# Ordering of the scalar engine's one-hot construction for the hot-table lookups in a fused DLRM tower kernel

A Trainium2 kernel in raw Bass, reviewed for correctness before it was run.

## The reference

~~~python
import numpy as np
import jax
import jax.numpy as jnp
def _softmax(x, axis=-1):
    return jax.nn.softmax(x, axis=axis)
def _gelu(x):
    return jax.nn.gelu(x, approximate=True)
def _silu(x):
    return jax.nn.silu(x)
def _sigmoid(x):
    return jax.nn.sigmoid(x)
def _layernorm(x, axis=-1, eps=1e-05):
    m = jnp.mean(x, axis=axis, keepdims=True)
    v = jnp.var(x, axis=axis, keepdims=True)
    return (x - m) / jnp.sqrt(v + eps)
def _scatter_add(tgt, idx, src, axis=0):
    return tgt.at[idx].add(src)
def _segment_sum(src, seg, n):
    return jax.ops.segment_sum(src, seg, n)
kernel_name = 'mk_dlrm_tower_d1_rec_r8_dc2d2c'
def setup_inputs(seed: int=0):
    np.random.seed(seed)
    _w = jnp.asarray
    def _rec_inputs():
        import jax
        import jax.numpy as jnp
        _tk = jax.random.key(seed)
        ids = jnp.stack([jax.random.randint(jax.random.fold_in(_tk, 200 + f), (512,), 0, v, jnp.int32) for f, v in enumerate([1250, 125000, 1250, 1250, 1000, 1250, 1250, 1000, 1000, 1250, 1250, 1000, 1000, 12500, 1250, 1000, 1250, 1250, 1250, 12500, 1000, 1000, 1000, 12500, 1250, 1000])], axis=1)
        tbl_0 = 0.05 * jax.random.normal(jax.random.fold_in(_tk, 500 + 0), (1250, 128), jnp.float32)
        tbl_1 = 0.05 * jax.random.normal(jax.random.fold_in(_tk, 500 + 1), (125000, 128), jnp.float32)
        tbl_2 = 0.05 * jax.random.normal(jax.random.fold_in(_tk, 500 + 2), (1250, 128), jnp.float32)
        tbl_3 = 0.05 * jax.random.normal(jax.random.fold_in(_tk, 500 + 3), (1250, 128), jnp.float32)
        tbl_4 = 0.05 * jax.random.normal(jax.random.fold_in(_tk, 500 + 4), (1000, 128), jnp.float32)
        tbl_5 = 0.05 * jax.random.normal(jax.random.fold_in(_tk, 500 + 5), (1250, 128), jnp.float32)
        tbl_6 = 0.05 * jax.random.normal(jax.random.fold_in(_tk, 500 + 6), (1250, 128), jnp.float32)
        tbl_7 = 0.05 * jax.random.normal(jax.random.fold_in(_tk, 500 + 7), (1000, 128), jnp.float32)
        tbl_8 = 0.05 * jax.random.normal(jax.random.fold_in(_tk, 500 + 8), (1000, 128), jnp.float32)
        tbl_9 = 0.05 * jax.random.normal(jax.random.fold_in(_tk, 500 + 9), (1250, 128), jnp.float32)
        tbl_10 = 0.05 * jax.random.normal(jax.random.fold_in(_tk, 500 + 10), (1250, 128), jnp.float32)
        tbl_11 = 0.05 * jax.random.normal(jax.random.fold_in(_tk, 500 + 11), (1000, 128), jnp.float32)
        tbl_12 = 0.05 * jax.random.normal(jax.random.fold_in(_tk, 500 + 12), (1000, 128), jnp.float32)
        tbl_13 = 0.05 * jax.random.normal(jax.random.fold_in(_tk, 500 + 13), (12500, 128), jnp.float32)
        tbl_14 = 0.05 * jax.random.normal(jax.random.fold_in(_tk, 500 + 14), (1250, 128), jnp.float32)
        tbl_15 = 0.05 * jax.random.normal(jax.random.fold_in(_tk, 500 + 15), (1000, 128), jnp.float32)
        tbl_16 = 0.05 * jax.random.normal(jax.random.fold_in(_tk, 500 + 16), (1250, 128), jnp.float32)
        tbl_17 = 0.05 * jax.random.normal(jax.random.fold_in(_tk, 500 + 17), (1250, 128), jnp.float32)
        tbl_18 = 0.05 * jax.random.normal(jax.random.fold_in(_tk, 500 + 18), (1250, 128), jnp.float32)
        tbl_19 = 0.05 * jax.random.normal(jax.random.fold_in(_tk, 500 + 19), (12500, 128), jnp.float32)
        tbl_20 = 0.05 * jax.random.normal(jax.random.fold_in(_tk, 500 + 20), (1000, 128), jnp.float32)
        tbl_21 = 0.05 * jax.random.normal(jax.random.fold_in(_tk, 500 + 21), (1000, 128), jnp.float32)
        tbl_22 = 0.05 * jax.random.normal(jax.random.fold_in(_tk, 500 + 22), (1000, 128), jnp.float32)
        tbl_23 = 0.05 * jax.random.normal(jax.random.fold_in(_tk, 500 + 23), (12500, 128), jnp.float32)
        tbl_24 = 0.05 * jax.random.normal(jax.random.fold_in(_tk, 500 + 24), (1250, 128), jnp.float32)
        tbl_25 = 0.05 * jax.random.normal(jax.random.fold_in(_tk, 500 + 25), (1000, 128), jnp.float32)
        _rk = jax.random.fold_in(_tk, 7)
        r_dense = -0.000520686 + 1.00062 * jax.random.normal(jax.random.fold_in(_rk, 101), (512, 128), jnp.float32)
        W_top1 = 0.0456912 * jax.random.normal(jax.random.fold_in(_tk, 801), (479, 512), jnp.float32)
        W_top2 = 0.0441942 * jax.random.normal(jax.random.fold_in(_tk, 802), (512, 256), jnp.float32)
        W_top3 = 0.0625 * jax.random.normal(jax.random.fold_in(_tk, 803), (256, 1), jnp.float32)
        b_top1 = jnp.zeros((512,), jnp.float32)
        b_top2 = jnp.zeros((256,), jnp.float32)
        return (r_dense, ids, tbl_0, tbl_1, tbl_2, tbl_3, tbl_4, tbl_5, tbl_6, tbl_7, tbl_8, tbl_9, tbl_10, tbl_11, tbl_12, tbl_13, tbl_14, tbl_15, tbl_16, tbl_17, tbl_18, tbl_19, tbl_20, tbl_21, tbl_22, tbl_23, tbl_24, tbl_25, W_top1, b_top1, W_top2, b_top2, W_top3)
    r_dense, ids, tbl_0, tbl_1, tbl_2, tbl_3, tbl_4, tbl_5, tbl_6, tbl_7, tbl_8, tbl_9, tbl_10, tbl_11, tbl_12, tbl_13, tbl_14, tbl_15, tbl_16, tbl_17, tbl_18, tbl_19, tbl_20, tbl_21, tbl_22, tbl_23, tbl_24, tbl_25, W_top1, b_top1, W_top2, b_top2, W_top3 = _rec_inputs()
    def _L0_rec_setup():
        import jax, jax.numpy as jnp
        import numpy as np
        B, NUM_EMBS, D = (2048, 26, 128)
        key = jax.random.key(seed)
        k1, k2 = jax.random.split(key)
        dense = jax.random.normal(k1, (B, D), dtype=jnp.float32)
        embs = jax.random.normal(k2, (B, NUM_EMBS, D), dtype=jnp.float32)
        return {'dense': dense, 'embs': embs}
    _L0_rec_all = _L0_rec_setup()
    _L0_rec_in = {k: v for k, v in _L0_rec_all.items() if k in ()}
    del _L0_rec_all
    return {'r_dense': r_dense, 'ids': ids, 'tbl_0': tbl_0, 'tbl_1': tbl_1, 'tbl_2': tbl_2, 'tbl_3': tbl_3, 'tbl_4': tbl_4, 'tbl_5': tbl_5, 'tbl_6': tbl_6, 'tbl_7': tbl_7, 'tbl_8': tbl_8, 'tbl_9': tbl_9, 'tbl_10': tbl_10, 'tbl_11': tbl_11, 'tbl_12': tbl_12, 'tbl_13': tbl_13, 'tbl_14': tbl_14, 'tbl_15': tbl_15, 'tbl_16': tbl_16, 'tbl_17': tbl_17, 'tbl_18': tbl_18, 'tbl_19': tbl_19, 'tbl_20': tbl_20, 'tbl_21': tbl_21, 'tbl_22': tbl_22, 'tbl_23': tbl_23, 'tbl_24': tbl_24, 'tbl_25': tbl_25, 'W_top1': W_top1, 'b_top1': b_top1, 'W_top2': W_top2, 'b_top2': b_top2, 'W_top3': W_top3}
def reference(r_dense, ids, tbl_0, tbl_1, tbl_2, tbl_3, tbl_4, tbl_5, tbl_6, tbl_7, tbl_8, tbl_9, tbl_10, tbl_11, tbl_12, tbl_13, tbl_14, tbl_15, tbl_16, tbl_17, tbl_18, tbl_19, tbl_20, tbl_21, tbl_22, tbl_23, tbl_24, tbl_25, W_top1, b_top1, W_top2, b_top2, W_top3):
    import jax
    import jax.numpy as jnp
    def _L0_rec_ref(dense, embs):
        import jax, jax.numpy as jnp
        import numpy as np
        B, NUM_EMBS, D = (2048, 26, 128)
        T = jnp.concatenate([dense[:, None, :], embs], axis=1)
        N = T.shape[1]
        Z = jnp.einsum('bnd,bmd->bnm', T, T)
        iu0, iu1 = jnp.triu_indices(N, k=1)
        return Z[:, iu0, iu1]
    e = jnp.stack([tbl_0[ids[:, 0]], tbl_1[ids[:, 1]], tbl_2[ids[:, 2]], tbl_3[ids[:, 3]], tbl_4[ids[:, 4]], tbl_5[ids[:, 5]], tbl_6[ids[:, 6]], tbl_7[ids[:, 7]], tbl_8[ids[:, 8]], tbl_9[ids[:, 9]], tbl_10[ids[:, 10]], tbl_11[ids[:, 11]], tbl_12[ids[:, 12]], tbl_13[ids[:, 13]], tbl_14[ids[:, 14]], tbl_15[ids[:, 15]], tbl_16[ids[:, 16]], tbl_17[ids[:, 17]], tbl_18[ids[:, 18]], tbl_19[ids[:, 19]], tbl_20[ids[:, 20]], tbl_21[ids[:, 21]], tbl_22[ids[:, 22]], tbl_23[ids[:, 23]], tbl_24[ids[:, 24]], tbl_25[ids[:, 25]]], axis=1)
    z = _L0_rec_ref(r_dense, e)
    z = z.reshape(z.shape[0], -1)
    h = jnp.concatenate([z, r_dense], axis=1)
    h = jnp.maximum(h @ W_top1 + b_top1, 0.0)
    h = jnp.maximum(h @ W_top2 + b_top2, 0.0)
    y = h @ W_top3
    return y
_drawn_inputs = setup_inputs
def setup_inputs(seed=0):
    import zlib
    import numpy as np
    out = dict(_drawn_inputs(seed))
    spreads = {'b_top1': (0.0, 0.1), 'b_top2': (0.0, 0.1)}
    factors = {}
    for name, (base, spread) in spreads.items():
        noise = np.random.default_rng([zlib.crc32(name.encode()), seed]).standard_normal(out[name].shape)
        drawn = base * np.exp(spread * noise) if base else spread * noise
        out[name] = jnp.asarray(drawn.astype(out[name].dtype))
    for name, factor in factors.items():
        out[name] = (out[name] * factor).astype(out[name].dtype)
    return out
~~~

## The kernel before

This version failed with a data race:

~~~text
RaceCondition: Single-core race (core 0)
WRITE(distance) without proper synchronization with prior op READ(distance) which is Activation instruction #8, but this WRITE is only synchronized with Activation instructions through #7.
Prior Instruction I-985 : ACT Activation wait:S[distance_ready]>=1 out=[dt.float32r@onehot_set+3072:[[8192, 125], [1, 512]]] in=[dt.float32@distance_set:[[1024, 125], [1, 512]], 1, -1, 0] func=ActivationFunctionType.Relu  update:S[onehot_act]++1
Current Instruction I-993 : ACT Activation wait:S[hot_rows_in]>=16 out=[dt.float32@distance_set:[[1024, 125], [1, 512]]] in=[dt.int32@hot_ids_sb_set+512:[[2048, 125], [1, 512]], dt.float32@hot_rows_sb_set+6:[[8, 125], [1, 1]], -1, 0] func=ActivationFunctionType.Abs  update:S[distance_ready]++1
~~~

~~~python
from contextlib import ExitStack
import concourse.bass as bass
from concourse import mybir
VOCABS = [1250, 125000, 1250, 1250, 1000, 1250, 1250, 1000, 1000, 1250, 1250, 1000, 1000, 12500, 1250, 1000,
          1250, 1250, 1250, 12500, 1000, 1000, 1000, 12500, 1250, 1000]
P = 128
B = 512
F = len(VOCABS)
HOT = [4, 7, 8, 11]
GATHERED = [f for f in range(F) if f not in HOT]
NH, NG = len(HOT), len(GATHERED)
KD = 6
V = F + 1
KH = 8
HP = VOCABS[HOT[0]] // KH
HALF = 64
TILE = 2 * HALF
TILES = B // TILE
HALVES = B // HALF
CHUNKS = HALF * NG // P
PIECES = 4
PS = HALF // PIECES
GROUP = 4
GROUPS = PS // GROUP
QUAD = 32
SLOTS = (F + 3) // 4
H1, H2 = 512, 256
N1, N2 = H1 // P, H2 // P
BANK = 512
def program(nc, table, ids, row_base, dense_t, hot_table, hot_ids, hot_rows, w1_pairs, w1_dense, b1, w2, b2, w3, y):
    f32, f32r, i32, u32 = mybir.dt.float32, mybir.dt.float32r, mybir.dt.int32, mybir.dt.uint32
    ALU = mybir.AluOpType
    ACT = mybir.ActivationFunctionType
    with ExitStack() as ctx:
        def sb(name, shape, dt=f32):
            return ctx.enter_context(nc.sbuf_tensor(name, shape, dt))
        def ps(name, shape):
            return ctx.enter_context(nc.psum_tensor(name, shape, f32))
        def sem(name):
            return ctx.enter_context(nc.semaphore(name))
        ids_sb = sb("ids_sb", [P, HALVES, CHUNKS], i32)
        base_sb = sb("base_sb", [P, CHUNKS], i32)
        all_rows = sb("all_rows", [P, HALVES, CHUNKS], i32)
        rows = sb("rows", [P, 2, CHUNKS], i32)
        gathered = sb("gathered", [P, 2, CHUNKS, P])
        ident = sb("ident", [P, P])
        hot_sb = sb("hot_sb", [HP, NH, KH, P])
        hot_high = sb("hot_high", [HP, NH, KH, P], f32r)
        hot_low = sb("hot_low", [HP, NH, KH, P], f32r)
        hot_ids_sb = sb("hot_ids_sb", [HP, NH, B], i32)
        hot_rows_sb = sb("hot_rows_sb", [HP, KH])
        onehot = sb("onehot", [HP, 2, KH, B], f32r)
        distance = sb("distance", [HP, KH - KD, B])
        extra = sb("extra", [P, NH + 1, B])
        vecs = sb("vecs", [P, 2, HALF, QUAD])
        pairs = sb("pairs", [P, SLOTS, TILE])
        w1p_sb = sb("w1p_sb", [P, SLOTS, H1])
        w1d_sb = sb("w1d_sb", [P, H1])
        b1_sb = sb("b1_sb", [P, N1])
        w2_sb = sb("w2_sb", [P, N1, H2])
        b2_sb = sb("b2_sb", [P, N2])
        w3_sb = sb("w3_sb", [P, N2])
        h1_sb = sb("h1_sb", [P, N1, TILE])
        h2_sb = sb("h2_sb", [P, N2, TILE])
        y_sb = sb("y_sb", [1, B])
        turned = ps("turned", [P, PIECES, BANK])
        dots = ps("dots", [P, 2, GROUPS, P])
        spare = ps("spare", [P, 2, BANK])
        h1_ps = [spare[:, i // 2, i % 2 * TILE:(i % 2 + 1) * TILE] for i in range(N1)]
        h2_ps = [spare[:, o, 2 * TILE:3 * TILE] for o in range(N2)]
        y_ps = spare[0:1, 0, 3 * TILE:4 * TILE]
        hot_ids_ps = [dots[0:HP, i, :, :].rearrange("p g c -> p (g c)") for i in range(2)]
        ids_in = sem("ids_in")
        base_in = sem("base_in")
        dense_in = sem("dense_in")
        hot_in = [sem(f"hot_in{f}") for f in range(NH)]
        hot_ids_in = [sem(f"hot_ids_in{f}") for f in range(NH)]
        hot_rows_in = sem("hot_rows_in")
        w1_in = sem("w1_in")
        w2_in = sem("w2_in")
        ident_zero = sem("ident_zero")
        ident_ready = sem("ident_ready")
        half_begun = sem("half_begun")
        rows_found = sem("rows_found")
        rows_ready = sem("rows_ready")
        landed = [sem(f"landed{c}") for c in range(2 * CHUNKS)]
        ids_ready = sem("ids_ready")
        high_ready = sem("high_ready")
        low_ready = sem("low_ready")
        onehot_dve = sem("onehot_dve")
        distance_ready = sem("distance_ready")
        onehot_act = sem("onehot_act")
        found_ready = sem("found_ready")
        found_out = sem("found_out")
        turned_ready = sem("turned_ready")
        vecs_dve = sem("vecs_dve")
        vecs_act = sem("vecs_act")
        extra_cols = sem("extra_cols")
        dots_ready = sem("dots_ready")
        pad_zero = sem("pad_zero")
        pairs_dve = sem("pairs_dve")
        pairs_act = sem("pairs_act")
        h1_low = sem("h1_low")
        pairs_free = sem("pairs_free")
        h1_dve = sem("h1_dve")
        h1_act = sem("h1_act")
        h2_sum = sem("h2_sum")
        h2_dve = sem("h2_dve")
        h2_act = sem("h2_act")
        y_sum = sem("y_sum")
        y_out = sem("y_out")
        stored = sem("stored")
        def piece_parts(k):
            lo, hi = k * PS * NG, (k + 1) * PS * NG
            whole, some = [], []
            for c in range(lo // P, -(-hi // P)):
                a, b = max(lo - c * P, 0), min(hi - c * P, P)
                if (a, b) == (0, P):
                    whole.append((c, a, b, c * P - lo))
                    continue
                if a == QUAD and b > 2 * QUAD:
                    some.append((c, a, 2 * QUAD, c * P + a - lo))
                    a = 2 * QUAD
                some.append((c, a, b, c * P + a - lo))
            return whole, some
        def evacuate(copy, m):
            half, k = divmod(m, PIECES)
            src = turned[:, k, 0:PS * NG].rearrange("p (s f) -> p s f", f=NG)
            return copy(vecs[:, half, k * PS:(k + 1) * PS, 0:NG], src)
        def spread(copy, m, quads):
            for j in quads:
                for q in range(4):
                    n = (F - q + 3) // 4
                    s0 = m * PS + j
                    cols = dots[QUAD * j:QUAD * j + F, m % 2, :, V * j + 1 + q:V * j + 1 + q + 4 * (n - 1) + 1:4]
                    dst = pairs[QUAD * q:QUAD * q + F, 0:n, s0:s0 + PS - GROUP + 1:GROUP]
                    last = copy(dst, cols.rearrange("p g t -> p t g"))
            return last
        block = ctx.enter_context(nc.Block())
        @block.sync
        def _(sp):
            def hot_ids_load(f):
                sp.dma_start(hot_ids_sb[:, f, :], hot_ids[f:f + 1, :].to_broadcast([HP, B])
                             ).then_inc(hot_ids_in[f], 16)
            sp.dma_start(ids_sb[:, :, :], ids).then_inc(ids_in, 16)
            for f in range(NH):
                sp.dma_start(hot_sb[:, f, :, :], hot_table[:, f, :, :]).then_inc(hot_in[f], 16)
                if f + 1 < NH:
                    hot_ids_load(f + 1)
            sp.dma_start(extra[:, NH, :], dense_t).then_inc(dense_in, 16)
            sp.dma_start(w1p_sb[:, :, :], w1_pairs).then_inc(w1_in, 16)
            sp.dma_start(w1d_sb[:, :], w1_dense).then_inc(w1_in, 16)
            sp.dma_start(w2_sb[:, :, :], w2).then_inc(w2_in, 16)
            sp.dma_start(b1_sb[:, :], b1).then_inc(w2_in, 16)
            sp.dma_start(b2_sb[:, :], b2).then_inc(w2_in, 16)
            sp.dma_start(w3_sb[:, :], w3).then_inc(w2_in, 16)
            sp.wait_ge(rows_found, 1)
            for h in range(2, HALVES):
                sp.wait_ge(turned_ready, 4 * h - 4)
                sp.wait_ge(rows_ready, 16 * (h - 1))
                sp.dma_start(rows[:, h % 2, :], all_rows[:, h, :]).then_inc(rows_ready, 16)
            sp.wait_ge(y_out, TILES + 1)
            sp.dma_start(y, y_sb[:, :]).then_inc(stored, 16)
            sp.wait_ge(stored, 16)
        @block.gpsimd
        def _(pool):
            nc.gpsimd.memset(ident[:, :], 0.0).then_inc(ident_zero, 1)
            pool.wait_ge(ident_zero, 1)
            nc.gpsimd.affine_select(out=ident[:, :], in_=ident[:, :], compare_op=ALU.not_equal, fill=1.0,
                                    base=0, pattern=[[-1, P]], channel_multiplier=1).then_inc(ident_ready, 1)
            nc.gpsimd.memset(vecs[:, :, :, V:QUAD], 0.0).then_inc(pad_zero, 1)
            nc.gpsimd.memset(pairs[:, :, :], 0.0).then_inc(pairs_free, 1)
            def gather(half):
                for c in range(CHUNKS):
                    nc.gpsimd.indirect_dma_start(
                        gathered[:, half, c, :], None, table,
                        bass.IndirectOffsetOnAxis(rows[:, half, c:c + 1].bitcast(u32), 0),
                    ).then_inc(landed[half * CHUNKS + c], 16)
            pool.wait_ge(rows_ready, 16)
            gather(0)
            gather(1)
            with pool.Fori(1, TILES) as t:
                for half in range(2):
                    pool.wait_ge(rows_ready, 32 * t + 16 * half)
                    pool.sem_inc(half_begun, 1)
                    gather(half)
        @block.tensor
        def _(pe):
            def look_up(f):
                if f >= 2:
                    pe.wait_ge(found_out, f - 1)
                for part in (hot_high, hot_low):
                    if part is hot_high:
                        pe.wait_ge(high_ready, f + 1)
                    else:
                        pe.wait_ge(low_ready, f + 1)
                    for k in range(KH):
                        if part is hot_high and k in (0, KD // 2):
                            pe.wait_ge(onehot_dve, 2 * f + (1 if k == 0 else 2))
                        if part is hot_high and k >= KD:
                            pe.wait_ge(onehot_act, (KH - KD) * f + k - KD + 1)
                        last = nc.tensor.matmul(spare[:, f % 2, :], part[:, f, k, :], onehot[:, f % 2, k, :],
                                                start=k == 0 and part is hot_high,
                                                stop=k == KH - 1 and part is hot_low)
                last.then_inc(found_ready, 1)
            def transposes(t, m):
                half, k = divmod(m, PIECES)
                def one(c, a, b, col):
                    return nc.tensor.transpose(turned[:, k, col:col + b - a], gathered[a:b, half, c, :],
                                               ident[a:b, a:b])
                whole, some = piece_parts(k)
                for part in some[:1] + some[-1:] + whole:
                    pe.wait_ge(landed[half * CHUNKS + part[0]], 16 * t + 16)
                    if part in whole:
                        one(*part)
                for part in some:
                    last = one(*part)
                last.then_inc(turned_ready, 1)
            def dot_products(t, m):
                pe.wait_ge((vecs_dve, vecs_act)[m % 2], 4 * t + m // 2 + 1)
                if m >= 2:
                    pe.wait_ge(pairs_dve, 8 * t + m - 1)
                    pe.wait_ge(pairs_act, 8 * t + m - 1)
                half, k = divmod(m, PIECES)
                for g in range(GROUPS):
                    at = k * PS + g * GROUP
                    group = vecs[:, half, at:at + GROUP, :]
                    last = nc.tensor.matmul(dots[:, m % 2, g, 0:GROUP * V], group.rearrange("p s v -> p (s v)"),
                                            group[:, :, 0:V], start=True, stop=True)
                last.then_inc(dots_ready, 1)
            def mlp(t, between=lambda m: None):
                dense = extra[:, NH, bass.ds(t * TILE, TILE)]
                def dense_share(i):
                    nc.tensor.matmul(h1_ps[i], w1d_sb[:, i * P:(i + 1) * P], dense, start=True, stop=False)
                pe.wait_ge(y_out, t + 1)
                dense_share(0)
                dense_share(2)
                pe.wait_ge(pairs_dve, 8 * t + 8)
                pe.wait_ge(pairs_act, 8 * t + 8)
                for i in range(N1):
                    if i % 2:
                        dense_share(i)
                    for s in range(SLOTS):
                        last = nc.tensor.matmul(h1_ps[i], w1p_sb[:, s, i * P:(i + 1) * P], pairs[:, s, :],
                                                start=False, stop=s == SLOTS - 1)
                    if i % 2:
                        last.then_inc((h1_low, pairs_free)[i // 2], 1)
                between(2)
                pe.wait_ge(h1_dve, t + 1)
                pe.wait_ge(h1_act, t + 1)
                for o in range(N2):
                    for i in range(N1):
                        last = nc.tensor.matmul(h2_ps[o], w2_sb[:, i, o * P:(o + 1) * P],
                                                h1_sb[:, i, :], start=i == 0, stop=i == N1 - 1)
                    last.then_inc(h2_sum, 1)
                between(3)
                pe.wait_ge(h2_dve, t + 1)
                pe.wait_ge(h2_act, t + 1)
                for o in range(N2):
                    last = nc.tensor.matmul(y_ps, w3_sb[:, o:o + 1], h2_sb[:, o, :],
                                            start=o == 0, stop=o == N2 - 1)
                last.then_inc(y_sum, 1)
            pe.wait_ge(ident_ready, 1)
            look_up(0)
            look_up(1)
            for m in range(PIECES):
                transposes(0, m)
            look_up(2)
            look_up(3)
            pe.wait_ge(pad_zero, 1)
            pe.wait_ge(found_out, NH)
            pe.wait_ge(w1_in, 32)
            pe.wait_ge(w2_in, 64)
            with pe.Fori(0, TILES - 1) as t:
                pe.wait_ge(extra_cols, t + 1)
                for m in range(2 * PIECES):
                    if 4 <= m + 2 < 8:
                        transposes(t, m + 2)
                    if m + 2 >= 8:
                        transposes(t + 1, m + 2 - 8)
                    dot_products(t, m)
                mlp(t, lambda m: transposes(t + 1, m))
            t = TILES - 1
            pe.wait_ge(extra_cols, t + 1)
            for m in range(2 * PIECES):
                if 4 <= m + 2 < 7:
                    transposes(t, m + 2)
                if m == 6:
                    transposes(t, 7)
                dot_products(t, m)
            mlp(t)
        @block.vector
        def _(dve):
            copy = nc.vector.tensor_copy
            def vectors(t, m):
                dve.wait_ge(turned_ready, 8 * t + m + 1)
                evacuate(copy, m).then_inc(vecs_dve, 1)
            def products(t, m):
                dve.wait_ge(dots_ready, 8 * t + m + 1)
                spread(copy, m, (0, 1)).then_inc(pairs_dve, 1)
            def mlp(t, last_tile=False):
                dve.wait_ge(h1_low, t + 1)
                for i in (0, 1):
                    last = nc.vector.tensor_scalar(h1_sb[:, i, :], h1_ps[i], b1_sb[:, i:i + 1], 0.0,
                                                   ALU.add, ALU.max)
                last.then_inc(h1_dve, 1)
                if not last_tile:
                    vectors(t + 1, 2)
                dve.wait_ge(h2_sum, N2 * t + 1)
                nc.vector.tensor_scalar(h2_sb[:, 0, :], h2_ps[0], b2_sb[:, 0:1], 0.0,
                                        ALU.add, ALU.max).then_inc(h2_dve, 1)
                dve.wait_ge(y_sum, t + 1)
                copy(y_sb[0:1, bass.ds(t * TILE, TILE)], y_ps).then_inc(y_out, 1)
            def look_up(f):
                dve.wait_ge(ids_ready, f + 1)
                if f >= 2:
                    dve.wait_ge(found_ready, f - 1)
                n = KD // 2
                for k in (0, n):
                    nc.vector.tensor_tensor(
                        onehot[:, f % 2, k:k + n, :], hot_ids_ps[f % 2].unsqueeze(1).to_broadcast([HP, n, B]),
                        hot_rows_sb[:, k:k + n].unsqueeze(2).to_broadcast([HP, n, B]), ALU.is_equal,
                    ).then_inc(onehot_dve, 1)
                dve.wait_ge(high_ready, f + 1)
                nc.vector.tensor_tensor(hot_low[:, f, :, :], hot_sb[:, f, :, :], hot_high[:, f, :, :].bitcast(f32),
                                        ALU.subtract).then_inc(low_ready, 1)
            nc.vector.memset(y_sb[:, :], 0.0).then_inc(y_out, 1)
            dve.wait_ge(ids_in, 16)
            dve.wait_ge(base_in, 16)
            base_all = base_sb[:, :].unsqueeze(1).to_broadcast([P, HALVES, CHUNKS])
            nc.vector.tensor_tensor(rows[:, :, :], ids_sb[:, 0:2, :], base_all[:, 0:2, :],
                                    ALU.add).then_inc(rows_ready, 16)
            nc.vector.tensor_tensor(all_rows[:, :, :], ids_sb[:, :, :], base_all, ALU.add).then_inc(rows_found, 1)
            dve.wait_ge(hot_rows_in, 16)
            look_up(0)
            look_up(1)
            look_up(2)
            vectors(0, 0)
            vectors(0, 2)
            look_up(3)
            dve.wait_ge(w2_in, 64)
            with dve.Fori(0, TILES - 1) as t:
                dve.wait_ge(pairs_free, t + 1)
                products(t, 0)
                products(t, 1)
                vectors(t, 4)
                products(t, 2)
                products(t, 3)
                vectors(t, 6)
                products(t, 4)
                products(t, 5)
                vectors(t + 1, 0)
                products(t, 6)
                products(t, 7)
                mlp(t)
            t = TILES - 1
            dve.wait_ge(pairs_free, t + 1)
            for m in range(2 * PIECES):
                products(t, m)
                if m in (1, 3):
                    vectors(t, m + 3)
            mlp(t, last_tile=True)
        @block.scalar
        def _(act):
            def copy(dst, src):
                return nc.scalar.activation(dst, src, ACT.Copy)
            def vectors(t, m):
                act.wait_ge(turned_ready, 8 * t + m + 1)
                evacuate(copy, m).then_inc(vecs_act, 1)
            def products(t, m):
                act.wait_ge(dots_ready, 8 * t + m + 1)
                spread(copy, m, (2, 3)).then_inc(pairs_act, 1)
            def not_gathered(t):
                copy(vecs[:, :, :, NG:V].rearrange("p h s v -> p v (h s)"),
                     extra[:, :, bass.ds(t * TILE, TILE)]).then_inc(extra_cols, 1)
            def mlp(t, last_tile=False):
                act.wait_ge(pairs_free, t + 2)
                for i in (2, 3):
                    last = nc.scalar.activation(h1_sb[:, i, :], h1_ps[i], ACT.Relu, bias=b1_sb[:, i:i + 1])
                last.then_inc(h1_act, 1)
                act.wait_ge(h2_sum, N2 * t + 2)
                nc.scalar.activation(h2_sb[:, 1, :], h2_ps[1], ACT.Relu, bias=b2_sb[:, 1:2]).then_inc(h2_act, 1)
                if not last_tile:
                    vectors(t + 1, 3)
            def split_table(f):
                act.wait_ge(hot_in[f], 16)
                copy(hot_high[:, f, :, :], hot_sb[:, f, :, :]).then_inc(high_ready, 1)
            def place_ids(f):
                act.wait_ge(hot_ids_in[f], 16)
                if f >= 2:
                    act.wait_ge(onehot_dve, 2 * (f - 1))
                copy(hot_ids_ps[f % 2], hot_ids_sb[:, f, :]).then_inc(ids_ready, 1)
            def one_hot(f):
                act.wait_ge(hot_rows_in, 16)
                if f >= 2:
                    act.wait_ge(found_ready, f - 1)
                for k in range(KD, KH):
                    nc.scalar.activation(distance[:, k - KD, :], hot_ids_sb[:, f, :], ACT.Abs,
                                         bias=hot_rows_sb[:, k:k + 1], scale=-1.0).then_inc(distance_ready, 1)
                for k in range(KD, KH):
                    act.wait_ge(distance_ready, (KH - KD) * f + k - KD + 1)
                    nc.scalar.activation(onehot[:, f % 2, k, :], distance[:, k - KD, :], ACT.Relu,
                                         bias=1.0, scale=-1.0).then_inc(onehot_act, 1)
            def keep_found(f):
                act.wait_ge(found_ready, f + 1)
                copy(extra[:, f, :], spare[:, f % 2, :]).then_inc(found_out, 1)
            act.dma_start(base_sb[:, :], row_base).then_inc(base_in, 16)
            act.dma_start(hot_ids_sb[:, 0, :], hot_ids[0:1, :].to_broadcast([HP, B])).then_inc(hot_ids_in[0], 16)
            act.dma_start(hot_rows_sb[:, :], hot_rows).then_inc(hot_rows_in, 16)
            for f in range(NH):
                place_ids(f)
                split_table(f)
                if f == 3:
                    vectors(0, 1)
                    vectors(0, 3)
                one_hot(f)
                if f:
                    keep_found(f - 1)
            keep_found(NH - 1)
            act.wait_ge(found_out, NH)
            act.wait_ge(dense_in, 16)
            not_gathered(0)
            act.wait_ge(pairs_free, 1)
            act.wait_ge(w2_in, 64)
            with act.Fori(0, TILES - 1) as t:
                products(t, 0)
                products(t, 1)
                products(t, 2)
                vectors(t, 5)
                products(t, 3)
                products(t, 4)
                vectors(t, 7)
                products(t, 5)
                products(t, 6)
                vectors(t + 1, 1)
                products(t, 7)
                not_gathered(t + 1)
                mlp(t)
            t = TILES - 1
            for m in range(2 * PIECES):
                products(t, m)
                if m in (2, 5):
                    vectors(t, m + 3 if m == 2 else 7)
            mlp(t, last_tile=True)
def kernel(**inputs):
    import numpy as np
    import concourse.bacc as bacc
    from concourse.bass_utils import run_bass_kernel_spmd
    x = {name: np.asarray(a) for name, a in inputs.items()}
    def chunked(a):
        return np.ascontiguousarray(a.reshape(-1, CHUNKS, P).transpose(2, 0, 1))
    first = np.cumsum([0] + [VOCABS[f] for f in GATHERED[:-1]]).astype(np.int32)
    w1 = x["W_top1"]
    ref_number = [f + 1 for f in GATHERED + HOT] + [0]
    pair_row = {pair: r for r, pair in enumerate(zip(*np.triu_indices(V, k=1)))}
    w1_pairs = np.zeros((P, SLOTS, H1), w1.dtype)
    for m in range(1, V):
        for n in range(m):
            r = pair_row[tuple(sorted((ref_number[n], ref_number[m])))]
            w1_pairs[QUAD * ((m - 1) % 4) + n, (m - 1) // 4] = w1[r]
    n_pairs = V * F // 2
    arrays = {
        "table": np.concatenate([x[f"tbl_{f}"] for f in GATHERED]),
        "ids": chunked(x["ids"][:, GATHERED]),
        "row_base": chunked(np.tile(first, (HALF, 1)))[:, 0, :],
        "dense_t": np.ascontiguousarray(x["r_dense"].T),
        "hot_table": np.ascontiguousarray(
            np.stack([x[f"tbl_{f}"].reshape(HP, KH, P) for f in HOT], axis=1)),
        "hot_ids": np.ascontiguousarray(x["ids"][:, HOT].T),
        "hot_rows": np.arange(HP * KH, dtype=np.float32).reshape(HP, KH),
        "w1_pairs": w1_pairs,
        "w1_dense": np.ascontiguousarray(w1[n_pairs:]),
        "b1": np.ascontiguousarray(x["b_top1"].reshape(N1, P).T),
        "w2": np.ascontiguousarray(x["W_top2"].reshape(N1, P, H2).transpose(1, 0, 2)),
        "b2": np.ascontiguousarray(x["b_top2"].reshape(N2, P).T),
        "w3": np.ascontiguousarray(x["W_top3"].reshape(N2, P).T),
    }
    nc = bacc.Bacc("TRN2", target_bir_lowering=False, num_devices=1)
    aps = [nc.dram_tensor(name, a.shape, mybir.dt.from_np(a.dtype), kind="ExternalInput").ap()
           for name, a in arrays.items()]
    y = nc.dram_tensor("y", (1, B), mybir.dt.float32, kind="ExternalOutput").ap()
    program(nc, *aps, y)
    r = run_bass_kernel_spmd(nc, [arrays], core_ids=[0])
    return r.results[0]["y"].reshape(B, 1)
~~~

## The change

The kernel gathers 22 embedding fields by indirect DMA. It looks up four 1000-row fields with one-hot matmuls, forms all pairwise dot products, and runs a three-layer MLP over four tiles of 128 samples. Two of the eight one-hot slices per hot field are built on ScalarE as Relu(1 - |row - id|), through a `distance` scratch buffer shared by all four fields. The change makes each field's `one_hot` wait until the previous fields' Relu results have completed, so that `distance` can be refilled safely.

~~~diff
--- before.py
+++ after.py
@@ -391,8 +391,10 @@
                     act.wait_ge(onehot_dve, 2 * (f - 1))
                 copy(hot_ids_ps[f % 2], hot_ids_sb[:, f, :]).then_inc(ids_ready, 1)
             def one_hot(f):
                 act.wait_ge(hot_rows_in, 16)
+                if f:
+                    act.wait_ge(onehot_act, (KH - KD) * f)
                 if f >= 2:
                     act.wait_ge(found_ready, f - 1)
                 for k in range(KD, KH):
                     nc.scalar.activation(distance[:, k - KD, :], hot_ids_sb[:, f, :], ACT.Abs,
~~~

## The check

The check is the build for the chip, then a run in the instruction-level simulator with its race detector on. The run must end, and the outputs must be finite and agree with the reference within bounds. The ways it can end:

A. it passes
B. a data race: two accesses to the same memory (SBUF, PSUM or DRAM) that nothing orders, a PSUM bank conflict among them
C. a semaphore race: a wait that different increments can meet, or an increment or clear that is not ordered with a wait and can change what the wait sees
D. deadlock or hang: instructions wait on each other for ever, whether the build finds the cycle, the simulator stops, or the run times out
E. NaN or inf turns up in an output or on the way
F. wrong values: finite, but they differ from the reference by more than the check allows
G. a read of memory that was never written or still holds another tile's data, or an access out of bounds
H. the build refuses the kernel: no space, an operand or instruction that the hardware rules do not allow, or a check of the builder such as low-precision accumulation
I. the chip stops the program with an error

## The review, before the run

**`distance`, the changed place.** The Abs activations write both slices and the Relu activations read them, all on ScalarE. The old fault was field 1's Abs overwriting a slice that field 0's Relu could still be reading.
- The new `act.wait_ge(onehot_act, (KH - KD) * f)` asks for 2, 4 and 6 at f = 1, 2, 3. Each earlier field adds exactly two increments, both from Relu, so every earlier read has finished.
- Read after write is held by `distance_ready` at 2f+1 and 2f+2.
- The wait names ScalarE's own earlier instructions and nothing later, so it cannot form a cycle.

**`onehot`.** Field f reuses slot f%2. Both writers wait `found_ready >= f - 1`, which is the last matmul of field f-2. PE waits `onehot_dve` 2f+1 and 2f+2, and `onehot_act` 2f+1 and 2f+2. Safe.

**`hot_ids_ps` in `dots`.** ScalarE rewrites bank f%2 after `onehot_dve >= 2*(f-1)`, when both compares of field f-2 are done. PE enters `dots` only after `found_out` 4, and `look_up(3)` needed `onehot_dve` 8. Safe.

**`spare`.**
- `look_up(f)` waits `found_out >= f-1` before reusing a bank.
- In the MLP, VectorE reads bank 0 after `h1_low` while PE fills bank 1.
- The h2 matmuls wait `h1_dve` and `h1_act`; the y matmul waits `h2_dve` and `h2_act`; the next tile waits `y_out >= t+1`.
- Each `start=True` falls in a bank whose earlier group is complete. `dense_share(2)` opens bank 1 and nothing restarts that bank before i=2 finishes.

**Startup progress.** ScalarE's `vectors(0,1)` and `vectors(0,3)` need transposes that PE issues after `look_up(1)`. That lookup needs only fields 0 and 1. `keep_found(2)` needs `look_up(2)`, whose VectorE part comes before `vectors(0,0)`. No cycle.

**`turned` and `vecs`.**
- Transposes run in m order, so `turned_ready` equals 8t+m+1.
- Each bank is refilled only after a dot product that waited for its evacuation: `transposes(t,4)` follows `dot_products(t,0)`, and `(t+1,0)` follows `(t,4)`.
- VectorE's `vectors(t+1,0)` follows `dots_ready >= 8t+6`. `not_gathered(t+1)` follows `dots_ready >= 8t+8`.
- In the last tile, piece 7 moves to m=6, still ahead of the dot product that needs it.

**`dots` and `pairs`.** From m=2 on, PE waits both pair counters at 8t+m-1, which is piece m-2. The MLP waits 8t+8. VectorE waits `pairs_free` t+1 and ScalarE waits t+2 in its MLP; the pool memset supplies the first count.

**Gathers.** The four pieces touch and wait for all 11 chunks. SP waits `turned_ready >= 4h-4` before refilling `rows`, and its DMAs are chained by `rows_ready >= 16*(h-1)`. Pool's waits of 32t+16·half match, ending at 112 for h=7. This chain also orders the reuse of `gathered`.

**Totals.** `y_out` reaches 5 and SP waits for 5. `w1_in` gets 32 and `w2_in` gets 64, each awaited in full.

**Indices and initialisation.** Pair groups have 7, 7, 6 and 6 entries, 26 in all. Unused `pairs` entries and `vecs` columns 27 to 31 are zeroed. The dense weights start at row 351, leaving 128 rows.

**Numerics.** Ids below 1000 make Relu(1 - |d|) exactly 0 or 1. Row sums stay below 2^24, where the Trainium skill's VectorE page says the fp32 datapath is exact for integers. The high/low table split limits float32r rounding.

**Least trust.** `spread` has VectorE and ScalarE reading one `dots` bank at once and writing interleaved columns of `pairs`. The reads use partitions 0–58 and 64–122, so the quadrants differ. The Trainium skill's PSUM page says different quadrants of one bank may be accessed together. The writes go to sample columns stepped by 4 at offsets 0, 1 and 2, 3, so they share no bytes. This holds if overlap is judged exactly. The earlier run stopped before reaching this code, so it is unproven.

Chances: A 82%, B 8%, C 2%, D 2%, E 1%, F 3%, G 1%, H 1%, I 0%.

Forecast: A.

## The result

The version passed the check.

## Why

**`distance`, the place that failed before.** The earlier run shows where to look. Its message names a write to `distance_set` from `hot_ids_sb_set+512` with bias `hot_rows_sb_set+6`, which is field 1's Abs for k = 6. The read is the Relu from the same slice into `onehot_set+3072`; since 3072 = 6 * 512, that is slot 0, k = 6, field 0.

Both run on ScalarE, and program order was not accepted as a fence. The write was covered "through #7" and the Relu was #8. ScalarE had waited on `distance_ready`, which counts Abs results and says nothing about the Relu reads.

The new `act.wait_ge(onehot_act, (KH - KD) * f)` waits on the reader's own completion. Each field raises `onehot_act` twice, only from Relu, so 2, 4 and 6 at f = 1, 2, 3 mean that every earlier Relu is done.

The wait is needed at every f ≥ 1, by the code:
- At f = 1 nothing else covers field 0.
- At f = 2, `found_ready >= 1` comes from `look_up(0)` and covers only field 0, while field 1 was the last to read `distance`.
- At f = 3, `found_ready >= 2` stops at field 1 in the same way.

**Slips that would have broken it (not run).**
- Adding the wait under the existing `if f >= 2:` leaves the reported race at f = 1.
- A value of 2f - 1 leaves the k = 7 Relu uncovered against the next k = 7 Abs.
- A value of 2(f + 1) makes ScalarE wait for Relus that stand later in its own stream, so it never proceeds.
- Waiting on `distance_ready` again proves the Abs writes, but not the previous field's Relu reads, which stand after them.

**`onehot`.** The new wait does not replace `act.wait_ge(found_ready, f - 1)`. `onehot_act` shows that Relu has written its slice; `found_ready` shows that PE has finished reading slot f%2 for field f-2. Both facts are needed from f = 2 on; the second is also held by `keep_found(f - 2)`, which waits for the same count of `found_ready` earlier in ScalarE's stream.

**`dots` and `pairs`.** VectorE takes quads (0, 1) and ScalarE quads (2, 3) of one bank. Their source partitions are 0–57 and 64–121, in separate quadrants. Their `pairs` columns step by `GROUP` from offsets 0, 1 and 2, 3, so they never meet. PE reuses a `dots` bank only after `pairs_dve` and `pairs_act` reach 8t + m - 1.

**`spare`.** `dense_share(1)` and `dense_share(3)` start their groups only after the other `h1_ps` group of the same bank has finished. Opening all four shares at once would put two open groups in one bank; the second start would make the first lose its dense term.

**What is not settled.** The two runs show that the added wait was enough. They do not show by removal that each other wait is needed, and the f = 2 and f = 3 arguments rest on reading the code. The size of the numerical margin is not shown.

## On a chip

No chip run is shown. `spread` lets VectorE and ScalarE read one `dots` bank at once, which by the Trainium skill's PSUM page was clean in measurements on different quadrants and raises a collision on the same quadrant. How closely the chip's float32r matmuls match the simulator's is supported by nothing shown.

## The review in hindsight

The forecast was right. The deciding step was the count: "The new `act.wait_ge(onehot_act, (KH - KD) * f)` asks for 2, 4 and 6", with two increments per field, "both from Relu". Together with the remark that the wait names only earlier ScalarE instructions, this closed both the race and the possible deadlock.

Two steps were thinner than they could be. The review did not show why the existing `found_ready` wait fails to cover `distance`; it trails by one field, which is what makes the new wait necessary at f = 2 and 3. It also gave the partitions read by `spread` as "0–58 and 64–122". The slices are `QUAD * j:QUAD * j + F` with F = 26, so they end at 57 and 121. The slip does not alter the conclusion about quadrants.

Naming `spread` as the place of least trust was reasonable, since the message shown concerned only the startup. The pass closed that doubt for the simulator.

## What to carry to other kernels

When a scratch buffer is written and read by the same engine and then refilled, look for a wait on the reader's completion; program order on one engine did not satisfy the race detector here. Check which instruction raises the semaphore: a count of the producer's writes that stand before the reads says nothing about when those reads end. For a wait that an engine places on its own work, through a semaphore that nothing else raises, add up the increments that are executed before it; the value must equal that sum to cover them all, and must not exceed it.
